# A change to a kernel

A Trainium2 kernel in raw Bass. Each change is traced through the code before it is run; then its result is given, and at the end why.

## The inputs

From the reference program:

~~~python
kernel_name = 'mk_conv_preact_d4_conv_nchw16_156f0f'
~~~

The reference program's inputs, by name, type and shape:

~~~text
x: float32 [64, 16, 128, 128]
L1_conv_weight_int8: float32 [16, 16, 3, 3]
L1_conv_scale_weight: float32 [16]
L1_conv_bias: float32 [16]
L2_conv_filter_w: float32 [16, 16, 5]
L3_conv_weight: float32 [16, 16, 3, 3]
~~~

## The kernel

This version passes the check below. Parts that the changes do not touch are left out, as marked.

~~~python
import concourse.bass as bass
from concourse import mybir
from contextlib import ExitStack
H = 128
C = 16
G = 8
CPG = C // G
RB = 8
NJ = H // RB
PW = H + 4
L = 2
EPS = 1e-5
TINY = 1e-30
MAGIC = 1.5 * 2.0 ** 23
QMAX = 127.0
XUP = 2.0 ** 8
WUP = 2.0 ** 14
SLOTS = 4
B_RING = 6
BPI = H * NJ // 512
HALO2 = [(-2, -2, 0), (-1, -1, 0), (-1, -2, 1), (RB, 1, RB - 1), (RB, 2, RB - 2), (RB + 1, 2, RB - 1)]
def conv_net(nc, x, ident, gmat, gsel, w1, w1h, w2, w2h, w3, w3h, scale_w, bias, x1d, out):
    f32 = mybir.dt.float32
    bf16 = mybir.dt.bfloat16
    f16 = mybir.dt.float16
    ALU = mybir.AluOpType
    ACT = mybir.ActivationFunctionType
    AX = mybir.AxisListType
    B = x.shape[0]
    def need(eng, sem, value):
        if not isinstance(value, int) or value > 0:
            eng.wait_ge(sem, value)
    def stand(eng, sem, value, also, count):
        eng.wait_ge(also, count)
        need(eng, sem, value)
    class Link:
        def __init__(self, eng, sem, base):
            self.eng, self.sem, self.at = eng, sem, base
        def done(self, ins):
            self.at = self.at + 1
            ins.then_inc(self.sem, 1)
            return ins
        def wait(self):
            self.eng.wait_ge(self.sem, self.at)
    def by_row(t, e):
        return t.rearrange("p (q e m) -> p e q m", e=2, m=C)[:, e, :, :]
    def images(step, first, last, turn):
        for i in range(first, last):
            step(i, i // turn, i % turn)
    keep = ExitStack()
    with keep:
        def persistent(name, shape, dt=f32):
            return keep.enter_context(nc.sbuf_tensor(name, shape, dt))
        def sem(name):
            return keep.enter_context(nc.semaphore(name))
# ... lines 56 to 70 left out
        banks = [keep.enter_context(nc.psum_tensor(f"bank{n}", [H, 512], f32)) for n in range(8)]
        FLAT = (NJ + 2) * PW
        taps = (None, 3, 5, 3)
        SK = RB - 1
        SFLAT = FLAT + 2 * RB
        kinds = (None, bf16, f16, f16)
        parts = (None, 1, 2, 2)
        mats = (None, 3, 2, 3)
        outer = (None, 6 * C, H, 6 * C)
        wt = [None] + [persistent(f"wt{l}", [H, parts[l], mats[l], H], kinds[l]) for l in (1, 2, 3)]
        wth = [None] + [persistent(f"wth{l}", [H, 2, 2, H] if l == 2 else [6 * C, parts[l], H], kinds[l])
                        for l in (1, 2, 3)]
        wf = [None] + [persistent(f"wf{l}", [H, taps[l], H]) for l in (1, 2, 3)]
        whf = [None] + [persistent(f"whf{l}", [outer[l], H]) for l in (1, 2, 3)]
        wsum = persistent("wsum", [H, H])
        wtop = [None, None] + [{k: persistent(f"w{k}{l}", [n, 1]) for k, n in (("p", H), ("1", 1), ("s", H), ("i", H), ("u", H))}
                               for l in (2, 3)]
        xn = [None] + [[persistent(f"xn{l}_{n}", [H, parts[l], FLAT], kinds[l]) for n in range(2)] for l in (1, 2, 3)]
        x1s = [persistent(f"X{n}", [H, C, H]) for n in range(2)]
        x1_in = [sem(f"x1_in{n}") for n in range(2)]
        const_loaded = sem("const_loaded")
        w_loaded = sem("w_loaded")
        W_PIECES = 3 + 2 + len(HALO2)
        w_top = sem("w_top")
        w_top_t = sem("w_top_t")
        unscale_ready = sem("unscale_ready")
        w_top_all = sem("w_top_all")
        w_chain = sem("w_chain")
        w_high = sem("w_high")
        w_split = sem("w_split")
        pads_zeroed = sem("pads_zeroed")
        ones_set = sem("ones_set")
        mem = ExitStack()
        with mem:
            def sb(name, shape, dt=f32):
                return mem.enter_context(nc.sbuf_tensor(name, shape, dt))
            X = x1s + [sb(f"X{n}", [H, C, H]) for n in range(2, SLOTS)]
            W = sb("W", [H, C, H])
            W16 = sb("W16", [H, 2, C, H], f16)
            YX = [sb(f"YX{n}", [H, C, 2 * H]) for n in range(2)]
# ... lines 111 to 113 left out
            S = sb("S", [H, C, H])
            AD = sb("AD", [H, G, CPG * H])
# ... lines 116 to 186 left out
            PADS = [(l, n) for l in (1, 2, 3) for n in range(2)]
            NORM = 4
            QUADS = C // 4
            A_FIRST, A_LAST = 1, 3
# ... lines 191 to 196 left out
            def known(i):
                return not isinstance(i, int) or 0 <= i < B
            with nc.Block() as block:
                @block.sync
                def _(sp):
                    def load(n, h, slot):
                        stand(sp, x1_stored[slot], 16 * h, const_loaded, 16 * 5)
                        stand(sp, reached, n - 3, const_loaded, 16 * 5)
                        sp.dma_start(X[slot][:, :, :], x[n, :, :, :]).then_inc(x_loaded[slot], 16)
                    def step(i, h, slot, last=False):
                        if not last:
                            load(i + 3, h + (slot + 3) // SLOTS, (slot + 3) % SLOTS)
                        stand(sp, out_ps, QUADS * (i + 1), const_loaded, 16 * 5)
                        sp.dma_start(x1d[i, :, :, 0:H].rearrange("j (r c) w -> (j r) c w", c=C),
                                     X[slot][:, :, :]).then_inc(x1_stored[slot], 16)
                    sp.dma_start(X[0][:, :, :], x[0, :, :, :]).then_inc(x_loaded[0], 16)
                    for t, s in ((idt, ident), (gm, gmat), (gs, gsel), (swt, scale_w), (bst, bias)):
                        sp.dma_start(t[:, :], s).then_inc(const_loaded, 16)
                    load(1, 0, 1)
                    load(2, 0, 2)
                    for l, body in ((1, w1), (2, w2), (3, w3)):
                        sp.dma_start(wf[l][:, :, :], body).then_inc(w_loaded, 16)
                    for l, rows in ((1, w1h), (3, w3h)):
                        sp.dma_start(whf[l][:, :], rows).then_inc(w_loaded, 16)
                    sp.wait_ge(ones_set, 4)
                    for k, (row, _, o) in enumerate(HALO2):
                        r = row % RB
                        sp.dma_start(whf[2][C * r:C * r + C, C * o:C * o + C],
                                     w2h[C * k:C * k + C, C * o:C * o + C]).then_inc(w_loaded, 16)
                    for i in range(A_FIRST):
                        step(i, i // SLOTS, i % SLOTS)
                    images(step, A_FIRST, B - A_LAST, SLOTS)
                    for i in range(B - A_LAST, B):
                        step(i, i // SLOTS, i % SLOTS, last=i + 3 >= B)
                    for n in range(SLOTS):
                        sp.wait_ge(x1_stored[n], 16 * (B // SLOTS))
                        if n < 2:
                            sp.wait_ge(reached, B - SLOTS + n + 1)
                            sp.dma_start(x1s[n][:, :, :],
                                         x1d[n, :, :, 0:H].rearrange("j p w -> p j w")).then_inc(x1_in[n], 16)
                @block.gpsimd
                def _(pool):
                    nc.gpsimd.memset(ones[:, :], 1.0).then_inc(ones_set, 1)
                    nc.gpsimd.memset(onesm[:, :], 1.0 / (2 * H)).then_inc(ones_set, 1)
                    nc.gpsimd.memset(onesv[:, :], 1.0 / (CPG * H * H)).then_inc(ones_set, 1)
                    nc.gpsimd.memset(whf[2][:, :], 0.0).then_inc(ones_set, 1)
                    nc.gpsimd.memset(wt[2][:, :, :, :], 0.0).then_inc(ones_set, 1)
                    nc.gpsimd.memset(wth[2][:, :, :, :], 0.0).then_inc(ones_set, 1)
                    def zero_pads(k):
                        l, n = PADS[k]
                        nc.gpsimd.memset(xn[l][n][:, :, :], 0.0).then_inc(pads_zeroed, 1)
                    def squares(k, n):
                        mean = m0[:, :] if k == 0 else mean1[:, n, :]
# ... lines 250 to 313 left out
                    def step(i, h, slot):
                        odd = slot % 2
                        prep, post, ahead = known(i + 1), known(i - 1), known(i + 2)
                        for q in range(QUADS):
                            sum12(i, q)
                        if post:
                            squares(1, i - 1)
                        for q in range(QUADS):
                            sum123(i, q)
                        for q in range(QUADS):
                            one_u6(i, q)
                        if ahead:
                            squares(0, i + 2)
                        if post:
                            add_eps(1, i - 1)
                        if prep:
                            first_e(i + 1, 1 - odd, 0)
                        if ahead:
                            add_eps(0, i + 2)
                        if post:
                            deviation(1, i - 1)
                        if prep:
                            first_e(i + 1, 1 - odd, 1)
                        if ahead:
                            deviation(0, i + 2)
                        if prep:
                            first_e(i + 1, 1 - odd, 2)
                            first_e(i + 1, 1 - odd, 3)
                        if ahead:
                            for q in range(QUADS):
                                lower_w(i + 2, q)
                        if 4 <= i < 4 + len(PADS):
                            zero_pads(i - 4)
# ... lines 347 to 367 left out
                def _(act):
# ... lines 369 to 392 left out
                    def copy_out(i, q, into, ps, sb, free=None):
# ... lines 394 to 396 left out
                        nc.scalar.activation(into[:, 4 * q:4 * q + 4, :],
                                             banks[q][:, :].rearrange("p (m w) -> p m w", m=4),
                                             ACT.Copy).then_inc(sb, 1)
                    def transposed(n, odd, q):
                        act.wait_ge(t_ps, 4 * n + q + 1)
                        nc.scalar.activation(YX[odd][:, 4 * q:4 * q + 4, H:2 * H],
                                             banks[4 + q % 2][:, :].rearrange("p (m w) -> p m w", m=4),
                                             ACT.Copy).then_inc(t_used, 1)
                    def upper_weights(l):
                        if l == 1:
                            act.wait_ge(w_loaded, 16 * W_PIECES)
                        else:
                            act.wait_ge(w_chain, (7, 13)[l - 2])
                        if l == 2:
                            act.wait_ge(ones_set, 6)
                            for to, of in ((wt[2], wsum), (wth[2], whf[2])):
                                for e in range(2):
                                    ins = nc.scalar.activation(by_row(to[:, 0, e, :], e), by_row(of[:, :], e), ACT.Copy)
                                ins.then_inc(w_high, 1)
                        else:
                            nc.scalar.activation(wt[l][:, 0, :, :], wf[l][:, :, :], ACT.Copy).then_inc(w_high, 1)
                            nc.scalar.activation(wth[l][:, 0, :], whf[l][:, :], ACT.Copy).then_inc(w_high, 1)
                    def upper_w(n, q):
                        if q == 0:
                            act.wait_ge(w_done, n + 1)
                            need(act, g_ps, 4 * n)
                        at = slice(4 * q, 4 * q + 4)
                        nc.scalar.activation(W16[:, 0, at, :], W[:, at, :], ACT.Copy).then_inc(w_upper, 1)
                    def normalise(n, slot, g):
                        if g == 0:
# ... lines 427 to 492 left out
                def _(dve):
# ... lines 494 to 593 left out
                    def weight_scale(l):
# ... lines 595 to 607 left out
                        else:
                            link.done(nc.vector.tensor_scalar(wf[l][:, :, :], wf[l][:, :, :], w["i"][:, 0:1], WUP,
                                                              ALU.mult, ALU.mult))
                        link.done(nc.vector.tensor_scalar(whf[l][:, :], whf[l][:, :], w["i"][0:outer[l], 0:1], WUP,
                                                          ALU.mult, ALU.mult))
                        nc.vector.tensor_scalar(w["u"][:, :], w["s"][:, :], 1.0 / (XUP * WUP), None,
                                                ALU.mult).then_inc(unscale_ready, 1)
                    def lower_weights(l):
                        dve.wait_ge(w_high, 2 * l)
                        if l == 2:
                            for to, of in ((wt[2], wsum), (wth[2], whf[2])):
                                for e in range(2):
                                    ins = nc.vector.tensor_tensor(by_row(to[:, 1, e, :], e), by_row(of[:, :], e),
                                                                  by_row(to[:, 0, e, :], e), ALU.subtract)
                                ins.then_inc(w_split, 1)
                        else:
                            nc.vector.tensor_tensor(wt[l][:, 1, :, :], wf[l][:, :, :], wt[l][:, 0, :, :],
                                                    ALU.subtract).then_inc(w_split, 1)
                            nc.vector.tensor_tensor(wth[l][:, 1, :], whf[l][:, :], wth[l][:, 0, :],
                                                    ALU.subtract).then_inc(w_split, 1)
                    def bns0(n, h, slot, g0=0, g1=G):
                        if g0 == 0:
                            dve.wait_ge(x_loaded[slot], 16 * h + 16)
                            need(dve, mean_ps[0], n)
                            need(dve, var_ps[0], n)
                        for g in range(g0, g1):
                            bn(0, slot, g)
# ... lines 635 to 751 left out
                def _(pe):
                    def mean(k, n):
                        st = (st0, st1)[k]
                        pe.wait_ge(stats[k], n + 1)
                        need(pe, var_sb[k], n)
                        if k == 0 and n > 1:
                            pe.wait_ge(c_ready, n)
                        nc.tensor.matmul(banks[6 + k][:, 0:2 * G], onesm[:, :],
                                         st[:, :, :].rearrange("p g (a b) -> p g a b", b=3)[:, :, :, 1],
                                         start=True, stop=True).then_inc(mean_ps[k], 1)
                    def var(k, n):
                        dq = small["dq"][k]
                        pe.wait_ge(dev_sq[k], n + 1)
                        nc.tensor.matmul(banks[6 + k][:, 2 * G:4 * G], onesv[:, :], dq[:, :, :], start=True,
                                         stop=True).then_inc(var_ps[k], 1)
# ... lines 767 to 919 left out
                    image_steps(pe, step)
                    pe.wait_ge(w_high, 6)
                    pe.wait_ge(w_split, 4)
                    mean(1, B - 1)
                    var(1, B - 1)
                    pe.wait_ge(top_done, 1)
                    pe.wait_ge(out_ps, QUADS * B)
                    nc.tensor.transpose(banks[0][0:1, 0:H], top[:, :], idt[:, :]).then_inc(top_t, 1)
                    pe.wait_ge(top_max, 1)
                    nc.tensor.matmul(banks[1][:, 0:1], ones[0:1, :], top1[:, :], start=True,
                                     stop=True).then_inc(top_all, 1)
        RUN = NJ * PW - (PW - H)
        HALO1 = [(-1, d, 0) for d in (-1, 0, 1)] + [(RB, d, RB - 1) for d in (-1, 0, 1)]
        HALO = (None, HALO1, HALO2, HALO1)
        with ExitStack() as mem:
            def sb(name, shape, dt=f32):
                return mem.enter_context(nc.sbuf_tensor(name, shape, dt))
            THIRD = 3
            xs = [None, x1s] + [[sb(f"x{l}_{n}", [H, NJ, H]) for n in range(k)] for l, k in ((2, 2), (3, THIRD))]
            T = sb("T", [H, NJ, H])
            xh = [None] + [None if l == 2 else [sb(f"xh{l}_{n}", [6 * C, parts[l], NJ * PW], kinds[l]) for n in range(2)]
                           for l in (1, 2, 3)]
            xk = [sb(f"xk{n}", [H, 2, SFLAT], f16) for n in range(2)]
            F = [None, None] + [sb(f"F{l}", [H, NJ, H]) for l in (2, 3)]
            bst_ = [None, None] + [sb(f"bs{l}", [H, BPI, 6]) for l in (2, 3)]
            dev = [None, None] + [sb(f"dv{l}", [H, 2 * BPI]) for l in (2, 3)]
            PART = 512 // 2
            cols = [None, None] + [{k: sb(f"{k}{l}", [H, 1]) for k in ("m", "s", "q", "ve", "sd", "ra", "rb", "r", "nb")}
                                   for l in (2, 3)]
            def padded(t, part):
                return t[:, part, :].rearrange("p (j w) -> p j w", w=PW)
            scaled_f = [None, None] + [sem(f"scaled_f{l}") for l in (2, 3)]
# ... lines 952 to 957 left out
            normed = [None] + [sem(f"normed{l}") for l in (1, 2, 3)]
            wrapped = sem("wrapped")
            wrap_chain = sem("wrap_chain")
            halo = [None] + [[sem(f"halo{l}_{n}") for n in range(2)] for l in (1, 2, 3)]
            skewed = halo[2]
            xk_zeroed = sem("xk_zeroed")
            conv_ps = [None] + [sem(f"conv_ps{l}") for l in (1, 2, 3)]
            evac = [None] + [sem(f"evac{l}") for l in (1, 2, 3)]
            bst_done = [None, None] + [sem(f"bst_done{l}") for l in (2, 3)]
            gmean = [None, None] + [sem(f"gmean{l}") for l in (2, 3)]
# ... lines 968 to 970 left out
            groot = [None, None] + [sem(f"groot{l}") for l in (2, 3)]
            gchain = [None, None] + [sem(f"gchain{l}") for l in (2, 3)]
            CH = 8
            LATE = (None, 0, 1, 3)
            STEPS = B + LATE[3]
            def there(i):
                return 0 <= i < B
            def xs_of(l, n):
                return xs[l][n % len(xs[l])]
            order = [(l, s - LATE[l], u) for s in range(STEPS) for l in (1, 3, 2) if there(s - LATE[l]) for u in range(BPI)]
            place = {piece: k for k, piece in enumerate(order)}
            def bank_of(l, n, u):
                return banks[place[l, n, u] % B_RING]
            def skew_row(eng, r, n):
                at, to = PW + L, PW + L + SK - r
                eng.dma_start(xk[n % 2][C * r:C * r + C, :, to:to + RUN],
                              xn[2][n % 2][C * r:C * r + C, :, at:at + RUN]).then_inc(skewed[n % 2], 16)
            def halo_copies(eng, l, n, above):
                for k, (row, shift, _) in enumerate(HALO[l]):
                    if (row < 0) == above:
                        r, at = row % RB, (0 if row < 0 else 2 * PW) + L + shift
                        eng.dma_start(xh[l][n % 2][C * k:C * k + C, :, 0:RUN],
                                      xn[l][n % 2][C * r:C * r + C, :, at:at + RUN]).then_inc(halo[l][n % 2], 16)
            with nc.Block() as block:
                @block.sync
                def _(sp):
                    def load(n):
                        stand(sp, evac[1], BPI * (n - 1), w_loaded, 16 * W_PIECES)
                        sp.dma_start(xs_of(1, n)[:, :, :],
                                     x1d[n, :, :, 0:H].rearrange("j p w -> p j w")).then_inc(x1_in[n % 2], 16)
                    def store(n):
                        sp.wait_ge(evac[3], BPI * (n + 1))
                        sp.dma_start(out[n, :, :, :], xs_of(3, n)[:, :, :]).then_inc(out_stored[n % THIRD], 16)
                    sp.wait_ge(normed[1], 1)
                    halo_copies(sp, 1, 0, False)
                    sp.wait_ge(xk_zeroed, 2)
                    for s in range(STEPS):
                        if there(s - 1):
                            sp.wait_ge(normed[2], s)
                            for r in range(RB):
                                skew_row(sp, r, s - 1)
                        if there(s + 2):
                            load(s + 2)
                        if there(s + 1):
                            sp.wait_ge(normed[1], s + 2)
                            halo_copies(sp, 1, s + 1, False)
                        if there(s - 3):
                            store(s - 3)
                        if there(s - 2):
                            sp.wait_ge(wrapped, 2 * (s - 1))
                            halo_copies(sp, 3, s - 2, False)
                    for k in range(THIRD):
                        sp.wait_ge(out_stored[k], 16 * len(range(k, B, THIRD)))
                @block.gpsimd
                def _(pool):
                    def lower(l, n):
                        pool.wait_ge(high[l], n + 1)
                        for a in range(0, NJ, 4):
                            ins = nc.gpsimd.tensor_tensor(padded(xn[l][n % 2], 1)[:, a + 1:a + 5, L:L + H],
                                                          F[l][:, a:a + 4, :],
                                                          padded(xn[l][n % 2], 0)[:, a + 1:a + 5, L:L + H],
                                                          ALU.subtract)
                        ins.then_inc(normed[l], 1)
                    for n in range(2):
                        nc.gpsimd.memset(xk[n][:, :, :], 0.0).then_inc(xk_zeroed, 1)
                    for s in range(STEPS):
                        if there(s - 2):
                            lower(3, s - 2)
                        if there(s):
                            lower(2, s)
                @block.scalar
                def _(act):
                    def wrap(i):
                        v = xn[3][i % 2][:, :, :].rearrange("p s (j w) -> p s j w", w=PW)
                        link = Link(act, wrap_chain, 2 * i)
                        act.wait_ge(normed[3], i + 1)
                        link.done(nc.scalar.activation(v[:, :, 1:NJ + 1, L - 1], v[:, :, 1:NJ + 1, L + H - 1],
                                                       ACT.Copy))
                        link.done(nc.scalar.activation(v[:, :, 1:NJ + 1, L + H], v[:, :, 1:NJ + 1, L], ACT.Copy))
                        link.wait()
                        nc.scalar.activation(v[:, :, 0, :], v[:, :, NJ, :], ACT.Copy).then_inc(wrapped, 1)
                        nc.scalar.activation(v[:, :, NJ + 1, :], v[:, :, 1, :], ACT.Copy).then_inc(wrapped, 1)
                    def quotients(n):
                        act.wait_ge(x1_in[n % 2], 16 * (n // 2) + 16)
                        need(act, normed[1], n)
                        nc.scalar.activation(T[:, :, :], xs_of(1, n)[:, :, :], ACT.Identity, scale=acol[:, n:n + 1],
                                             bias=ncol[:, n:n + 1]).then_inc(quotient, 1)
                    def upper(l, n):
                        act.wait_ge(scale_set[l], n + 1)
                        need(act, normed[l], n)
                        nc.scalar.activation(F[l][:, :, :], xs_of(l, n)[:, :, :], ACT.Identity, scale=cols[l]["r"][:, 0:1],
                                             bias=cols[l]["nb"][:, 0:1]).then_inc(scaled_f[l], 1)
                        act.wait_ge(scaled_f[l], n + 1)
                        nc.scalar.activation(padded(xn[l][n % 2], 0)[:, 1:NJ + 1, L:L + H], F[l][:, :, :],
                                             ACT.Copy).then_inc(high[l], 1)
                    def root(l, n):
                        act.wait_ge(gvar_sb[l], n + 1)
                        nc.scalar.activation(cols[l]["sd"][:, :], cols[l]["ve"][:, :],
                                             ACT.Sqrt).then_inc(groot[l], 1)
                    def first(n):
                        act.wait_ge(normed[1], n + 1)
                        halo_copies(act, 1, n, True)
                        nc.scalar.activation(xs_of(1, n)[:, :, :], xs_of(1, n)[:, :, :], ACT.Identity,
                                             bias=bst[:, 0:1]).then_inc(biased, 1)
                    quotients(0)
                    first(0)
                    for s in range(STEPS):
                        if there(s + 1):
                            quotients(s + 1)
                        if there(s - 2):
                            root(3, s - 2)
                            upper(3, s - 2)
                        if there(s + 1):
                            first(s + 1)
                        if there(s):
                            root(2, s)
                        if there(s - 2):
                            wrap(s - 2)
                            act.wait_ge(wrapped, 2 * (s - 1))
                            halo_copies(act, 3, s - 2, True)
                        if there(s):
                            upper(2, s)
                @block.vector
                def _(dve):
                    def clamp(n):
                        dve.wait_ge(quotient, n + 1)
                        nc.vector.tensor_scalar(T[:, :, :], T[:, :, :], QMAX, MAGIC, ALU.min, ALU.add).then_inc(clamped, 1)
                    def integers(n):
                        dve.wait_ge(clamped, n + 1)
                        nc.vector.tensor_scalar(padded(xn[1][n % 2], 0)[:, 1:NJ + 1, L:L + H], T[:, :, :], MAGIC, -QMAX,
                                                ALU.subtract, ALU.max).then_inc(normed[1], 1)
                    def residual(l, n, u):
                        at = slice(4 * u, 4 * u + 4)
# ... lines 1104 to 1193 left out
                def _(pe):
                    def bank_free(l, n, u):
                        k = place[l, n, u] - B_RING
                        if k >= 0:
                            m, i, v = order[k]
                            pe.wait_ge(evac[m], BPI * i + v + 1)
                    def conv(l, n, u):
                        bank = bank_of(l, n, u)[:, :]
                        if u == 0:
                            pe.wait_ge(normed[l], n + 1)
                            if l == 3:
                                pe.wait_ge(wrapped, 2 * n + 2)
                        bank_free(l, n, u)
                        products = [(0, 0)] if l == 1 else [(0, 0), (0, 1), (1, 0)]
                        for k in range(taps[l]):
                            at = L + k - taps[l] // 2
                            for a, b in products:
                                v = padded(xn[l][n % 2], b)[:, 4 * u + 1:4 * u + 5, at:at + H]
                                nc.tensor.matmul(bank, wt[l][:, a, k, :], v, start=(k == a == b == 0), stop=False)
                        if u == 0:
                            pe.wait_ge(halo[l][n % 2], 16 * 6 * (n // 2 + 1))
                        for a, b in products:
                            v = xh[l][n % 2][:, b, :].rearrange("p (j w) -> p j w", w=PW)[:, 4 * u:4 * u + 4, 0:H]
                            ins = nc.tensor.matmul(bank, wth[l][:, a, :], v, start=False, stop=(a, b) == products[-1])
                        ins.then_inc(conv_ps[l], 1)
                    def diagonals(n, u):
                        bank = bank_of(2, n, u)
                        if u == 0:
                            pe.wait_ge(skewed[n % 2], 16 * RB * (n // 2 + 1))
                        bank_free(2, n, u)
                        def rows(b, o, back):
                            at = (4 * u + 1) * PW + L + SK - o + back * (PW + RB)
                            return xk[n % 2][:, b, at:at + 4 * PW].rearrange("p (j w) -> p j w", w=PW)[:, :, 0:H]
                        for a, b in [(0, 0), (0, 1), (1, 0)]:
                            for e in range(2):
                                for q in range(4):
                                    nc.tensor.matmul(bank[32 * q:32 * q + 32, :], wt[2][:, a, e, 32 * q:32 * q + 32],
                                                     rows(b, 2 * q + e, 0), start=(a == b == e == 0),
                                                     stop=(a == e == 1 and q in (1, 2)))
                            for e in range(2):
                                for q, back in ((0, -1), (3, 1)):
                                    ins = nc.tensor.matmul(bank[32 * q:32 * q + 32, :], wth[2][:, a, e, 32 * q:32 * q + 32],
                                                           rows(b, 2 * q + e, back), start=False, stop=(a == e == 1))
                        ins.then_inc(conv_ps[2], 1)
                    def mean(l, n):
                        pe.wait_ge(bst_done[l], n + 1)
                        need(pe, gvar_sb[l], n)
                        nc.tensor.matmul(banks[4 + l][:, 0:1], gm[:, :], cols[l]["s"][:, :], start=True,
                                         stop=True).then_inc(gmean[l], 1)
                    def var(l, n):
                        pe.wait_ge(spread[l], n + 1)
                        nc.tensor.matmul(banks[4 + l][:, 1:2], gm[:, :], cols[l]["q"][:, :], start=True,
                                         stop=True).then_inc(gvar[l], 1)
                    for s in range(STEPS):
                        if there(s):
                            for u in range(BPI):
                                conv(1, s, u)
                        if there(s - 2):
                            mean(3, s - 2)
                        for u in range(BPI):
                            if there(s - 3):
                                conv(3, s - 3, u)
                            if there(s - 2) and u == 0:
                                var(3, s - 2)
                            if there(s):
                                if u == 1:
                                    mean(2, s)
                                if u == 3:
                                    var(2, s)
                        if there(s - 1):
                            for u in range(BPI):
                                diagonals(s - 1, u)
def kernel(x, L1_conv_weight_int8, L1_conv_scale_weight, L1_conv_bias, L2_conv_filter_w, L3_conv_weight):
    import numpy as np
    import concourse.bacc as bacc
# ... lines 1269 to 1271 left out
    B = x.shape[0]
# ... lines 1273 to 1283 left out
        for k, (row, s, o) in enumerate(rows):
            t[k, :, o, :] = w[(slice(None), slice(None)) + row_tap(row - o, s)].T
        return t.reshape(len(rows) * C, RB * C)
    def square(d, s):
        return (d + 1, s + 1) if abs(d) <= 1 else None
    def diagonal(d, s):
        return (s + 2,) if d == s else None
# ... lines 1291 to 1294 left out
    same = np.arange(RB * C) % C // CPG
    arrays = {
# ... lines 1297 to 1303 left out
        "scale_w": np.ascontiguousarray(np.tile(np.asarray(L1_conv_scale_weight), RB)[:, None]),
        "bias": np.ascontiguousarray(np.tile(np.asarray(L1_conv_bias), RB)[:, None]),
# ... lines 1306 to 1308 left out
    args = [nc.dram_tensor(f"in_{k}", a.shape, f32, kind="ExternalInput").ap() for k, a in arrays.items()]
    x1d = nc.dram_tensor("x1_scratch", (B, NJ, RB * C, H + 16), f32, kind="Internal").ap()
    out = nc.dram_tensor("out_0", (B, RB * C, NJ, H), f32, kind="ExternalOutput").ap()
# ... lines 1312 to 1316 left out
~~~

## The check

Each version is built for the chip and then run in the instruction-level simulator with its race detector on. The run must end, and the outputs must be finite and agree with the reference within bounds. A version can fail by a data race, a semaphore race, a deadlock, NaN or inf, wrong values, a read of memory that it has not written, or a refusal by the build. The simulator fills memory that was never written with NaN and refuses most reads of bytes that still belong to an earlier tile. The race detector takes semaphore waits and drains, with what follows from them, as order. Queue order serves between TensorE's matmuls and transposes, except in the row-tile case below; on another engine it does not order a compute instruction's write after an earlier compute instruction's read, whatever the distance. It also counts as data races, when nothing orders them, two engines on one PSUM bank and 32-partition quadrant, reads included; two matmuls from different row tiles of one tiling mode into one bank and quadrant; and two Pool instructions in which different Q7 cores both read or both write the same 16 partitions, the cores being counted from each operand's start partition. A wait on an engine's compute instruction covers its earlier compute instructions. Most reads of SBUF or PSUM bytes last written under another tensor's name are refused, padding included.

## Change 1, to the kernel above

~~~diff
--- before.py
+++ after.py
@@ -18,6 +18,7 @@
 SLOTS = 4
 B_RING = 6
 BPI = H * NJ // 512
+HALO1 = [(-1, d, 0) for d in (-1, 0, 1)] + [(RB, d, RB - 1) for d in (-1, 0, 1)]
 HALO2 = [(-2, -2, 0), (-1, -1, 0), (-1, -2, 1), (RB, 1, RB - 1), (RB, 2, RB - 2), (RB + 1, 2, RB - 1)]
 def conv_net(nc, x, ident, gmat, gsel, w1, w1h, w2, w2h, w3, w3h, scale_w, bias, x1d, out):
     f32 = mybir.dt.float32
@@ -76,12 +77,14 @@
         kinds = (None, bf16, f16, f16)
         parts = (None, 1, 2, 2)
         mats = (None, 3, 2, 3)
-        outer = (None, 6 * C, H, 6 * C)
+        edges = (None, [(row, d + 1, o) for row, d, o in HALO1], [(row, 0, o) for row, _, o in HALO2],
+                 [(row, d + 1, o) for row, d, o in HALO1])
+        planes = (None, 3, 1, 3)
         wt = [None] + [persistent(f"wt{l}", [H, parts[l], mats[l], H], kinds[l]) for l in (1, 2, 3)]
-        wth = [None] + [persistent(f"wth{l}", [H, 2, 2, H] if l == 2 else [6 * C, parts[l], H], kinds[l])
+        wth = [None] + [persistent(f"wth{l}", [H, 2, 2, H] if l == 2 else [H, parts[l], 3, H], kinds[l])
                         for l in (1, 2, 3)]
         wf = [None] + [persistent(f"wf{l}", [H, taps[l], H]) for l in (1, 2, 3)]
-        whf = [None] + [persistent(f"whf{l}", [outer[l], H]) for l in (1, 2, 3)]
+        whf = [None] + [persistent(f"whf{l}", [H, planes[l], H]) for l in (1, 2, 3)]
         wsum = persistent("wsum", [H, H])
         wtop = [None, None] + [{k: persistent(f"w{k}{l}", [n, 1]) for k, n in (("p", H), ("1", 1), ("s", H), ("i", H), ("u", H))}
                                for l in (2, 3)]
@@ -90,7 +93,7 @@
         x1_in = [sem(f"x1_in{n}") for n in range(2)]
         const_loaded = sem("const_loaded")
         w_loaded = sem("w_loaded")
-        W_PIECES = 3 + 2 + len(HALO2)
+        W_PIECES = 3 + sum(len(edges[l]) for l in (1, 2, 3))
         w_top = sem("w_top")
         w_top_t = sem("w_top_t")
         unscale_ready = sem("unscale_ready")
@@ -216,13 +219,12 @@
                     load(2, 0, 2)
                     for l, body in ((1, w1), (2, w2), (3, w3)):
                         sp.dma_start(wf[l][:, :, :], body).then_inc(w_loaded, 16)
-                    for l, rows in ((1, w1h), (3, w3h)):
-                        sp.dma_start(whf[l][:, :], rows).then_inc(w_loaded, 16)
-                    sp.wait_ge(ones_set, 4)
-                    for k, (row, _, o) in enumerate(HALO2):
-                        r = row % RB
-                        sp.dma_start(whf[2][C * r:C * r + C, C * o:C * o + C],
-                                     w2h[C * k:C * k + C, C * o:C * o + C]).then_inc(w_loaded, 16)
+                    sp.wait_ge(ones_set, 6)
+                    for l, rows in ((1, w1h), (2, w2h), (3, w3h)):
+                        for k, (row, plane, o) in enumerate(edges[l]):
+                            r = row % RB
+                            sp.dma_start(whf[l][C * r:C * r + C, plane, C * o:C * o + C],
+                                         rows[C * k:C * k + C, C * o:C * o + C]).then_inc(w_loaded, 16)
                     for i in range(A_FIRST):
                         step(i, i // SLOTS, i % SLOTS)
                     images(step, A_FIRST, B - A_LAST, SLOTS)
@@ -239,7 +241,8 @@
                     nc.gpsimd.memset(ones[:, :], 1.0).then_inc(ones_set, 1)
                     nc.gpsimd.memset(onesm[:, :], 1.0 / (2 * H)).then_inc(ones_set, 1)
                     nc.gpsimd.memset(onesv[:, :], 1.0 / (CPG * H * H)).then_inc(ones_set, 1)
-                    nc.gpsimd.memset(whf[2][:, :], 0.0).then_inc(ones_set, 1)
+                    for l in (1, 2, 3):
+                        nc.gpsimd.memset(whf[l][:, :, :], 0.0).then_inc(ones_set, 1)
                     nc.gpsimd.memset(wt[2][:, :, :, :], 0.0).then_inc(ones_set, 1)
                     nc.gpsimd.memset(wth[2][:, :, :, :], 0.0).then_inc(ones_set, 1)
                     def zero_pads(k):
@@ -408,14 +411,14 @@
                         else:
                             act.wait_ge(w_chain, (7, 13)[l - 2])
                         if l == 2:
-                            act.wait_ge(ones_set, 6)
-                            for to, of in ((wt[2], wsum), (wth[2], whf[2])):
+                            act.wait_ge(ones_set, 8)
+                            for to, of in ((wt[2], wsum[:, :]), (wth[2], whf[2][:, 0, :])):
                                 for e in range(2):
-                                    ins = nc.scalar.activation(by_row(to[:, 0, e, :], e), by_row(of[:, :], e), ACT.Copy)
+                                    ins = nc.scalar.activation(by_row(to[:, 0, e, :], e), by_row(of, e), ACT.Copy)
                                 ins.then_inc(w_high, 1)
                         else:
                             nc.scalar.activation(wt[l][:, 0, :, :], wf[l][:, :, :], ACT.Copy).then_inc(w_high, 1)
-                            nc.scalar.activation(wth[l][:, 0, :], whf[l][:, :], ACT.Copy).then_inc(w_high, 1)
+                            nc.scalar.activation(wth[l][:, 0, :, :], whf[l][:, :, :], ACT.Copy).then_inc(w_high, 1)
                     def upper_w(n, q):
                         if q == 0:
                             act.wait_ge(w_done, n + 1)
@@ -608,22 +611,22 @@
                         else:
                             link.done(nc.vector.tensor_scalar(wf[l][:, :, :], wf[l][:, :, :], w["i"][:, 0:1], WUP,
                                                               ALU.mult, ALU.mult))
-                        link.done(nc.vector.tensor_scalar(whf[l][:, :], whf[l][:, :], w["i"][0:outer[l], 0:1], WUP,
+                        link.done(nc.vector.tensor_scalar(whf[l][:, :, :], whf[l][:, :, :], w["i"][:, 0:1], WUP,
                                                           ALU.mult, ALU.mult))
                         nc.vector.tensor_scalar(w["u"][:, :], w["s"][:, :], 1.0 / (XUP * WUP), None,
                                                 ALU.mult).then_inc(unscale_ready, 1)
                     def lower_weights(l):
                         dve.wait_ge(w_high, 2 * l)
                         if l == 2:
-                            for to, of in ((wt[2], wsum), (wth[2], whf[2])):
+                            for to, of in ((wt[2], wsum[:, :]), (wth[2], whf[2][:, 0, :])):
                                 for e in range(2):
-                                    ins = nc.vector.tensor_tensor(by_row(to[:, 1, e, :], e), by_row(of[:, :], e),
+                                    ins = nc.vector.tensor_tensor(by_row(to[:, 1, e, :], e), by_row(of, e),
                                                                   by_row(to[:, 0, e, :], e), ALU.subtract)
                                 ins.then_inc(w_split, 1)
                         else:
                             nc.vector.tensor_tensor(wt[l][:, 1, :, :], wf[l][:, :, :], wt[l][:, 0, :, :],
                                                     ALU.subtract).then_inc(w_split, 1)
-                            nc.vector.tensor_tensor(wth[l][:, 1, :], whf[l][:, :], wth[l][:, 0, :],
+                            nc.vector.tensor_tensor(wth[l][:, 1, :, :], whf[l][:, :, :], wth[l][:, 0, :, :],
                                                     ALU.subtract).then_inc(w_split, 1)
                     def bns0(n, h, slot, g0=0, g1=G):
                         if g0 == 0:
@@ -929,16 +932,12 @@
                     nc.tensor.matmul(banks[1][:, 0:1], ones[0:1, :], top1[:, :], start=True,
                                      stop=True).then_inc(top_all, 1)
         RUN = NJ * PW - (PW - H)
-        HALO1 = [(-1, d, 0) for d in (-1, 0, 1)] + [(RB, d, RB - 1) for d in (-1, 0, 1)]
-        HALO = (None, HALO1, HALO2, HALO1)
         with ExitStack() as mem:
             def sb(name, shape, dt=f32):
                 return mem.enter_context(nc.sbuf_tensor(name, shape, dt))
             THIRD = 3
             xs = [None, x1s] + [[sb(f"x{l}_{n}", [H, NJ, H]) for n in range(k)] for l, k in ((2, 2), (3, THIRD))]
             T = sb("T", [H, NJ, H])
-            xh = [None] + [None if l == 2 else [sb(f"xh{l}_{n}", [6 * C, parts[l], NJ * PW], kinds[l]) for n in range(2)]
-                           for l in (1, 2, 3)]
             xk = [sb(f"xk{n}", [H, 2, SFLAT], f16) for n in range(2)]
             F = [None, None] + [sb(f"F{l}", [H, NJ, H]) for l in (2, 3)]
             bst_ = [None, None] + [sb(f"bs{l}", [H, BPI, 6]) for l in (2, 3)]
@@ -958,9 +957,9 @@
             normed = [None] + [sem(f"normed{l}") for l in (1, 2, 3)]
             wrapped = sem("wrapped")
             wrap_chain = sem("wrap_chain")
-            halo = [None] + [[sem(f"halo{l}_{n}") for n in range(2)] for l in (1, 2, 3)]
-            skewed = halo[2]
+            skewed = [sem(f"skewed{n}") for n in range(2)]
             xk_zeroed = sem("xk_zeroed")
+            upper_ps = sem("upper_ps")
             conv_ps = [None] + [sem(f"conv_ps{l}") for l in (1, 2, 3)]
             evac = [None] + [sem(f"evac{l}") for l in (1, 2, 3)]
             bst_done = [None, None] + [sem(f"bst_done{l}") for l in (2, 3)]
@@ -971,6 +970,7 @@
             groot = [None, None] + [sem(f"groot{l}") for l in (2, 3)]
             gchain = [None, None] + [sem(f"gchain{l}") for l in (2, 3)]
             CH = 8
+            BEHIND = 2
             LATE = (None, 0, 1, 3)
             STEPS = B + LATE[3]
             def there(i):
@@ -979,18 +979,10 @@
                 return xs[l][n % len(xs[l])]
             order = [(l, s - LATE[l], u) for s in range(STEPS) for l in (1, 3, 2) if there(s - LATE[l]) for u in range(BPI)]
             place = {piece: k for k, piece in enumerate(order)}
+            products = (None, [(0, 0)], [(0, 0), (0, 1), (1, 0)], [(0, 0), (0, 1), (1, 0)])
+            length = [None] + [len(products[l]) * mats[l] for l in (1, 2, 3)]
             def bank_of(l, n, u):
                 return banks[place[l, n, u] % B_RING]
-            def skew_row(eng, r, n):
-                at, to = PW + L, PW + L + SK - r
-                eng.dma_start(xk[n % 2][C * r:C * r + C, :, to:to + RUN],
-                              xn[2][n % 2][C * r:C * r + C, :, at:at + RUN]).then_inc(skewed[n % 2], 16)
-            def halo_copies(eng, l, n, above):
-                for k, (row, shift, _) in enumerate(HALO[l]):
-                    if (row < 0) == above:
-                        r, at = row % RB, (0 if row < 0 else 2 * PW) + L + shift
-                        eng.dma_start(xh[l][n % 2][C * k:C * k + C, :, 0:RUN],
-                                      xn[l][n % 2][C * r:C * r + C, :, at:at + RUN]).then_inc(halo[l][n % 2], 16)
             with nc.Block() as block:
                 @block.sync
                 def _(sp):
@@ -1001,24 +993,23 @@
                     def store(n):
                         sp.wait_ge(evac[3], BPI * (n + 1))
                         sp.dma_start(out[n, :, :, :], xs_of(3, n)[:, :, :]).then_inc(out_stored[n % THIRD], 16)
-                    sp.wait_ge(normed[1], 1)
-                    halo_copies(sp, 1, 0, False)
+                    def skew(n, part):
+                        for r in range(RB):
+                            at, to = PW + L, PW + L + SK - r
+                            sp.dma_start(xk[n % 2][C * r:C * r + C, part, to:to + RUN],
+                                         xn[2][n % 2][C * r:C * r + C, part, at:at + RUN]).then_inc(skewed[n % 2], 16)
                     sp.wait_ge(xk_zeroed, 2)
                     for s in range(STEPS):
-                        if there(s - 1):
-                            sp.wait_ge(normed[2], s)
-                            for r in range(RB):
-                                skew_row(sp, r, s - 1)
                         if there(s + 2):
                             load(s + 2)
-                        if there(s + 1):
-                            sp.wait_ge(normed[1], s + 2)
-                            halo_copies(sp, 1, s + 1, False)
                         if there(s - 3):
                             store(s - 3)
-                        if there(s - 2):
-                            sp.wait_ge(wrapped, 2 * (s - 1))
-                            halo_copies(sp, 3, s - 2, False)
+                        if there(s):
+                            need(sp, conv_ps[2], BPI * (s - 1))
+                            sp.wait_ge(high[2], s + 1)
+                            skew(s, 0)
+                            sp.wait_ge(normed[2], s + 1)
+                            skew(s, 1)
                     for k in range(THIRD):
                         sp.wait_ge(out_stored[k], 16 * len(range(k, B, THIRD)))
                 @block.gpsimd
@@ -1069,7 +1060,6 @@
                                              ACT.Sqrt).then_inc(groot[l], 1)
                     def first(n):
                         act.wait_ge(normed[1], n + 1)
-                        halo_copies(act, 1, n, True)
                         nc.scalar.activation(xs_of(1, n)[:, :, :], xs_of(1, n)[:, :, :], ACT.Identity,
                                              bias=bst[:, 0:1]).then_inc(biased, 1)
                     quotients(0)
@@ -1084,12 +1074,9 @@
                             first(s + 1)
                         if there(s):
                             root(2, s)
+                            upper(2, s)
                         if there(s - 2):
                             wrap(s - 2)
-                            act.wait_ge(wrapped, 2 * (s - 1))
-                            halo_copies(act, 3, s - 2, True)
-                        if there(s):
-                            upper(2, s)
                 @block.vector
                 def _(dve):
                     def clamp(n):
@@ -1197,45 +1184,40 @@
                         if k >= 0:
                             m, i, v = order[k]
                             pe.wait_ge(evac[m], BPI * i + v + 1)
-                    def conv(l, n, u):
-                        bank = bank_of(l, n, u)[:, :]
-                        if u == 0:
+                    def ready(l, n):
+                        if l == 2:
+                            pe.wait_ge(skewed[n % 2], 16 * 2 * RB * (n // 2 + 1))
+                        else:
                             pe.wait_ge(normed[l], n + 1)
                             if l == 3:
                                 pe.wait_ge(wrapped, 2 * n + 2)
-                        bank_free(l, n, u)
-                        products = [(0, 0)] if l == 1 else [(0, 0), (0, 1), (1, 0)]
-                        for k in range(taps[l]):
-                            at = L + k - taps[l] // 2
-                            for a, b in products:
-                                v = padded(xn[l][n % 2], b)[:, 4 * u + 1:4 * u + 5, at:at + H]
-                                nc.tensor.matmul(bank, wt[l][:, a, k, :], v, start=(k == a == b == 0), stop=False)
-                        if u == 0:
-                            pe.wait_ge(halo[l][n % 2], 16 * 6 * (n // 2 + 1))
-                        for a, b in products:
-                            v = xh[l][n % 2][:, b, :].rearrange("p (j w) -> p j w", w=PW)[:, 4 * u:4 * u + 4, 0:H]
-                            ins = nc.tensor.matmul(bank, wth[l][:, a, :], v, start=False, stop=(a, b) == products[-1])
-                        ins.then_inc(conv_ps[l], 1)
-                    def diagonals(n, u):
-                        bank = bank_of(2, n, u)
-                        if u == 0:
-                            pe.wait_ge(skewed[n % 2], 16 * RB * (n // 2 + 1))
-                        bank_free(2, n, u)
-                        def rows(b, o, back):
-                            at = (4 * u + 1) * PW + L + SK - o + back * (PW + RB)
-                            return xk[n % 2][:, b, at:at + 4 * PW].rearrange("p (j w) -> p j w", w=PW)[:, :, 0:H]
-                        for a, b in [(0, 0), (0, 1), (1, 0)]:
-                            for e in range(2):
-                                for q in range(4):
-                                    nc.tensor.matmul(bank[32 * q:32 * q + 32, :], wt[2][:, a, e, 32 * q:32 * q + 32],
-                                                     rows(b, 2 * q + e, 0), start=(a == b == e == 0),
-                                                     stop=(a == e == 1 and q in (1, 2)))
-                            for e in range(2):
-                                for q, back in ((0, -1), (3, 1)):
-                                    ins = nc.tensor.matmul(bank[32 * q:32 * q + 32, :], wth[2][:, a, e, 32 * q:32 * q + 32],
-                                                           rows(b, 2 * q + e, back), start=False, stop=(a == e == 1))
-                        ins.then_inc(conv_ps[2], 1)
+                    def strips(l, n, u, half, i):
+                        a, b = products[l][i // mats[l]]
+                        k = i % mats[l]
+                        if half == 0 and i == 0:
+                            if u == 0:
+                                ready(l, n)
+                            bank_free(l, n, u)
+                        bank = bank_of(l, n, u)
+                        part = slice(64 * half, 64 * half + 64)
+                        for q in range(4):
+                            back = {(1, 0): -1, (0, 3): 1}.get((half, q), 0)
+                            cols_ = slice(32 * q, 32 * q + 32)
+                            w = (wth if back else wt)[l][part, a, k, cols_]
+                            if l == 2:
+                                at = (4 * u + 1) * PW + L + SK - (2 * q + k) + back * (PW + RB)
+                                v = xk[n % 2][part, b, at:at + 4 * PW].rearrange("p (j w) -> p j w", w=PW)[:, :, 0:H]
+                            else:
+                                at = 4 * u + 1 + back
+                                v = padded(xn[l][n % 2], b)[part, at:at + 4, L + k - 1:L + k - 1 + H]
+                            ins = nc.tensor.matmul(bank[cols_, :], w, v, start=(half == i == 0),
+                                                   stop=(half == 1 and i == length[l] - 1))
+                        if half == 1 and i == length[l] - 1:
+                            ins.then_inc(conv_ps[l], 1)
+                        if half == 0 and i == length[l] - 1:
+                            ins.then_inc(upper_ps, 1)
                     def mean(l, n):
+                        finish(l - 1, n, BPI - 1)
                         pe.wait_ge(bst_done[l], n + 1)
                         need(pe, gvar_sb[l], n)
                         nc.tensor.matmul(banks[4 + l][:, 0:1], gm[:, :], cols[l]["s"][:, :], start=True,
@@ -1244,25 +1226,44 @@
                         pe.wait_ge(spread[l], n + 1)
                         nc.tensor.matmul(banks[4 + l][:, 1:2], gm[:, :], cols[l]["q"][:, :], start=True,
                                          stop=True).then_inc(gvar[l], 1)
+                    below = [0, 0]
+                    def lower_strips():
+                        k, i = below
+                        strips(*order[k], 1, i)
+                        below[:] = [k, i + 1] if i + 1 < length[order[k][0]] else [k + 1, 0]
+                    def piece(l, n, u):
+                        k = place[l, n, u]
+                        for i in range(length[l]):
+                            strips(l, n, u, 0, i)
+                            if below[0] < k - (i == 0):
+                                lower_strips()
+                        while below[0] < k - BEHIND:
+                            lower_strips()
+                    def finish(l, n, u):
+                        k = place[l, n, u]
+                        while below[0] <= k:
+                            if below[1] == 0:
+                                pe.wait_ge(upper_ps, below[0] + 1)
+                            lower_strips()
                     for s in range(STEPS):
-                        if there(s):
-                            for u in range(BPI):
-                                conv(1, s, u)
+                        for u in range(BPI):
+                            if there(s):
+                                piece(1, s, u)
                         if there(s - 2):
                             mean(3, s - 2)
                         for u in range(BPI):
                             if there(s - 3):
-                                conv(3, s - 3, u)
+                                piece(3, s - 3, u)
                             if there(s - 2) and u == 0:
                                 var(3, s - 2)
-                            if there(s):
-                                if u == 1:
-                                    mean(2, s)
-                                if u == 3:
-                                    var(2, s)
-                        if there(s - 1):
-                            for u in range(BPI):
-                                diagonals(s - 1, u)
+                            if there(s) and u == 1:
+                                mean(2, s)
+                        for u in range(BPI):
+                            if there(s - 1):
+                                piece(2, s - 1, u)
+                            if there(s) and u == 0:
+                                var(2, s)
+                    finish(*order[-1])
 def kernel(x, L1_conv_weight_int8, L1_conv_scale_weight, L1_conv_bias, L2_conv_filter_w, L3_conv_weight):
     import numpy as np
     import concourse.bacc as bacc
~~~

### Trace

1. Hunks in order.
- `HALO1` moves to module level.
- `edges` and `planes` replace `outer`. `wth[1]`, `wth[3]` become `[H, parts, 3, H]`, and `whf[l]` becomes `[H, planes[l], H]`.
- `W_PIECES` becomes 3 + 18 = 21.
- The sync queue waits `ones_set` 6, then issues 18 block loads into `whf`.
- Pool zeroes three `whf`, so `ones_set` ends at 8.
- `upper_weights`, `weight_scale` and `lower_weights` take the new shapes, with a wait of 8.
- `xh`, `halo` and the halo copies go. `skewed` becomes its own semaphore pair, and `upper_ps`, `BEHIND`, `products` and `length` are new.
- Sync skews part 0 after `high[2]` and part 1 after `normed[2]`. On ScalarE `upper(2, s)` now runs before `wrap`.
- PE: `conv` and `diagonals` become `strips` (64 contraction rows, 32 output columns), scheduled by `piece`, `lower_strips` and `finish`.

2. Weight loading. Are the `whf` zeros in place before the block loads? Pool raises `ones_set` by 3 for the constants and by 3 for `whf[1..3]`. `sp.wait_ge(ones_set, 6)` covers all three. `wt[2]` and `wth[2]` bring it to 8, which is what `upper_weights(2)` awaits. Loads number 3 bodies + 6 + 6 + 6 = 21 = `W_PIECES`. Each block writes different rows or columns: for layer 1, row -1 gives r = 7, planes 0..2, o = 0; row 8 gives r = 0, o = 7.

3. Shapes in the splits. `wth[l][:, 0, :, :]` against `whf[l][:, :, :]` is `[128, 3, 128]` on both sides. For layer 2, `whf[2][:, 0, :]` is `[128, 128]`, as `wsum[:, :]` is. The operand `w["i"][:, 0:1]` has 128 rows, matching. Parts of `weight_scale` and everything inside the partly omitted `edges`, `column_sums` and `residual` regions cannot be judged. Growth in the persistent area is 0.5 + 1 KiB for `wth` and 1 + 1 KiB for `whf`; the total cannot be formed.

4. Does half-row selection drop a term? `strips` uses `wth` only for (half 1, q 0, back -1) and (half 0, q 3, back +1). Output rows 0 and 1 take input rows up to 3 at most, so the local rows 4..7 contribute nothing there, and rows -2, -1 sit at r = 6, 7, within partitions 64..127. The mirror holds for rows 6, 7, whose halo rows are r = 0, 1. All terms survive.

5. Bounds in `xk`. The minimum index is u = 0, q = 0, k = 1, back = -1: 132 + 2 + 7 - 1 - 140 = 0. The maximum start is u = 3, q = 3, k = 0, back = 1: 13·132 + 9 - 6 + 140 = 1859, and 1859 + 528 = 2387, under `SFLAT` = 18·132 + 16 = 2392. The memsets that raise `xk_zeroed` fill the unskewed part under the same tensor name. For layers 1 and 3 the row index runs 0..17, inside the 18 padded rows.

6. Skew counts. Each image posts 2·8 DMAs of 16, so `16 * 2 * RB * (n // 2 + 1)` is exact for the image's slot. Overwriting `xk[s % 2]` waits for `conv_ps[2]` at 4(s-1), which is image s-2 complete, and `conv_ps[2]` is posted on the last lower strip. Image s-1 uses the other buffer. Closed by `need(sp, conv_ps[2], BPI * (s - 1))`.

7. Overwrites of `xn[2]` and `xn[3]`. `upper(2, s)` needs `scale_set[2]` for s, which descends from PE's `mean(2, s)`. PE issued `piece(2, s-2, ...)` before that, and its `ready` waited for all skew DMAs of s-2. `upper(3, n)` descends from `mean(3, n)`, whose `finish(2, n, 3)` has issued every lower strip up to place (2, n, 3); `order` puts layer 3 image n-2 before that. The statistics matmul follows those strips, so its completion chain comes after them. `xn[1]`'s writer wait is partly among omitted lines.

8. Progress. Can a bank wait be stuck behind an unissued lower strip? After piece k, the `while` leaves `below[0]` at k-2 or more. Piece k+1 waits for evacuation of piece k-5, whose strips have all been issued. `finish` waits for `upper_ps` at `below[0] + 1`, and at that moment the uppers are already on the queue. No cycle appears there.

9. Accumulation flags. `start=(half == i == 0)` sets it for q = 0..3, once in each quadrant's first strip. Each quadrant is its own zero region, as the Trainium skill's PSUM page states, so the four starts do not disturb each other. The remaining matmuls add.

10. Row tiles. Half 0 reads partitions 0..63 and half 1 reads 64..127; both are 64 rows by 32 columns, hence one tiling mode with row positions 0 and 64. For one piece, both halves write the same `bank[cols_, :]`. The Trainium skill's PSUM page says that different row tiles may not access the same bank at the same time, and that software must synchronise them. The order from half 0 to half 1 of one piece therefore needs a wait. Which line supplies it?

11. First trips at s = 0. `piece(1, 0, 0)`: k = 0, length 3. The tests are 0 < -1 and then 0 < 0, both false; 12 upper matmuls go to `banks[0]`, the last three-strip entry raising `upper_ps` to 1 on completion. `below` = [0, 0]; `while 0 < -2` is false.
`piece(1, 0, 1)`: k = 1. At i = 0, `strips` calls `bank_free`, with 1 - 6 < 0, so no wait; u = 1, so no `ready`. The test 0 < 0 is false. At i = 1, four uppers go to `banks[1]`, then 0 < 1 holds and `lower_strips()` issues `strips(1, 0, 0, 1, 0)`: half 1 into `banks[0]`, quadrants 0..3.

12. What lies between the last upper strip into `banks[0]` and this lower strip? Eight matmuls into `banks[1]` and no wait. The only `pe.wait_ge(upper_ps, ...)` stands inside `finish`, which first runs at `mean(2, 0)`, after all four layer-1 pieces. Could program order suffice? The TensorE page does report that matmuls start and complete in order, yet it also shows matmuls of different row groups overlapping, and the stated detector rule excludes queue order across row tiles. Distance in the queue is no semaphore edge, so the pair stays unordered.

13. A middle trip. At later pieces, `bank_free` waits for evacuation of piece k-6, which says nothing about the upper strips of k-1 or k-2. `ready` waits for other engines' work on inputs. So the lower strips issued from `piece` lack that edge in general; those begun by `finish` with `below[1] == 0` have it. At the last trip `finish(*order[-1])` has it for every piece it starts.

14. Forecast. Weights, bounds, skew counts and progress hold on the printed lines. The outstanding place is `lower_strips()` called from `piece`: row tile 64 writes `banks[0]` quadrant 0 with no semaphore after row tile 0 wrote there, already at the second piece and on every schedule. A data race between two TensorE writes in PSUM is the expected first failure. The remaining doubt is whether intervening matmuls count as separation.

Verdict before the run: it fails with a data race (chance of passing: 21 in 100).

### Result

The version failed with a data race.

~~~text
PsumBankConflict: PSUM bank conflict (core 0): PE WRITE(bank0) and the earlier PE WRITE(bank0) both use PSUM bank 0, partitions 0-31, and nothing orders them: the earlier instruction is PE instruction #12687 and engine PE is only synchronized with PE instructions through #12678. PSUM collision: two Tensor Engine matmuls from different row tiles (stationary operands at SBUF partitions 0 and 64, tiling mode 64x32) write the same PSUM bank quadrant (partitions 0-31 and 0-31) without ordering. The PE array runs different row tiles of one tiling mode concurrently; on trn2 this is NRT error 1004 (PSUM_COLLISION) at 4 or more fp32 columns per matmul and silently wrong sums at 1-2 columns.
Prior Instruction I-47758 :  PE Matmult out=[dt.float32@bank0_set:[[512, 32], [1, 512]]] in=[dt.bfloat16@xn1_0_set+135:[[2376, 64], [132, 4], [1, 128]], dt.bfloat16@wt1_set+256:[[384, 64], [1, 32]]] start_tensor_calc=False stop_tensor_calc=False tile_size=(64, 32) tile_position=(0, 0) 
Current Instruction I-47770 :  PE Matmult out=[dt.float32@bank0_set:[[512, 32], [1, 512]]] in=[dt.bfloat16@xn1_0_set+152065:[[2376, 64], [132, 4], [1, 128]], dt.bfloat16@wth1_set+24576:[[384, 64], [1, 32]]] start_tensor_calc=False stop_tensor_calc=False tile_size=(64, 32) tile_position=(64, 0) 
~~~

## Trying a fix

Steps 11 to 13 found this fault. I-47758 is the last upper strip of `piece(1, 0, 0)` for q 0; I-47770 is `strips(1, 0, 0, 1, 0)`, called from `piece`. PE is synchronised only through #12678, short of #12687. Every piece's first lower strip needs the `upper_ps` wait, whichever function calls `lower_strips`.

~~~diff
--- before.py
+++ after.py
@@ -1230,4 +1230,6 @@
                     def lower_strips():
                         k, i = below
+                        if i == 0:
+                            pe.wait_ge(upper_ps, k + 1)
                         strips(*order[k], 1, i)
                         below[:] = [k, i + 1] if i + 1 < length[order[k][0]] else [k + 1, 0]
@@ -1243,6 +1245,4 @@
                         k = place[l, n, u]
                         while below[0] <= k:
-                            if below[1] == 0:
-                                pe.wait_ge(upper_ps, below[0] + 1)
                             lower_strips()
                     for s in range(STEPS):
~~~

Each piece posts `upper_ps` once, in the order of `order`, and its first lower strip now waits for k + 1. The guards let lower strips start only after that increment is queued, so this wait cannot block itself. The remaining risk is a fault hidden so far: `mean` and `var` may stall PE while lower strips are unissued that the left-out VectorE order evacuates first. That could deadlock, but passing remains more likely. Chance of passing: 70 in 100.

The patched version deadlocked.

~~~text
DeadlockException: Deadlock detected!
simulate(): machine quiescent with 69 timeline(s) still parked — deadlock:
  core 0 I-38130: parked on SemWait { wait: SyncWait { sync_type: semaphore, id: 212, ant_name: Some("evac1"), wait_mode: sem_ge_imm, wait_value: Some(12), wait_reg: None }, receive_overhead_ns: 0 }
  core 0 I-39632: parked on SemWait { wait: SyncWait { sync_type: semaphore, id: 191, ant_name: Some("high3"), wait_mode: sem_ge_imm, wait_value: Some(1), wait_reg: None }, receive_overhead_ns: 35 }
  core 0 I-39633: parked on DeviceAcquire { device: Engine { engine: Pool, component: WAIT_STAGE }, role: OTHER, parts: DeviceParts { mask: 65535, mode: 0 } }
  core 0 I-39634: parked on DeviceAcquire { device: Engine { engine: Pool, component: WAIT_STAGE }, role: OTHER, parts: DeviceParts { mask: 65535, mode: 0 } }
[cut]
~~~

### A second try, on top of the first

The first fault is gone, and a deadlock that it hid shows in the printed part; the list is cut. `load(4)` waits for `evac1` 12, all of `(1, 2, u)`. Pool's `lower(3, 0)` waits for `high3` 1. In step 2 PE issues the uppers at places 12 to 15, but `mean(3, 0)` finishes only place 11. Place 15 has no lower strip, so `conv_ps[1]` cannot reach 12. `mean(3, 0)` and `var(3, 0)` follow with no piece between them. VectorE likely evacuates layer 1 before it supplies one of their inputs; its order is left out. The narrow `finish(l - 1, n, BPI - 1)` set this off. A repair has to issue every pending lower strip before PE waits for another engine's statistics or a new image. `var` and `ready` have the same gap.

~~~diff
--- before.py
+++ after.py
@@ -1218,5 +1218,5 @@
                             ins.then_inc(upper_ps, 1)
                     def mean(l, n):
-                        finish(l - 1, n, BPI - 1)
+                        finish()
                         pe.wait_ge(bst_done[l], n + 1)
                         need(pe, gvar_sb[l], n)
@@ -1224,8 +1224,10 @@
                                          stop=True).then_inc(gmean[l], 1)
                     def var(l, n):
+                        finish()
                         pe.wait_ge(spread[l], n + 1)
                         nc.tensor.matmul(banks[4 + l][:, 1:2], gm[:, :], cols[l]["q"][:, :], start=True,
                                          stop=True).then_inc(gvar[l], 1)
                     below = [0, 0]
+                    issued = [0]
                     def lower_strips():
                         k, i = below
@@ -1236,4 +1238,6 @@
                     def piece(l, n, u):
                         k = place[l, n, u]
+                        if u == 0:
+                            finish()
                         for i in range(length[l]):
                             strips(l, n, u, 0, i)
@@ -1242,7 +1246,7 @@
                         while below[0] < k - BEHIND:
                             lower_strips()
-                    def finish(l, n, u):
-                        k = place[l, n, u]
-                        while below[0] <= k:
+                        issued[0] = k + 1
+                    def finish():
+                        while below[0] < issued[0]:
                             lower_strips()
                     for s in range(STEPS):
@@ -1264,5 +1268,5 @@
                             if there(s) and u == 0:
                                 var(2, s)
-                    finish(*order[-1])
+                    finish()
 def kernel(x, L1_conv_weight_int8, L1_conv_scale_weight, L1_conv_bias, L2_conv_filter_w, L3_conv_weight):
     import numpy as np
~~~

Every statistics wait and every image's first piece now follows the lower strips of all issued pieces, as in the passing version, where no piece was left open. Each drained piece has its uppers queued, so `upper_ps` will arrive, and the race order stays. Inside an image the lag of up to two pieces remains against a ring of six. Left-out VectorE waits and the moved `var(2, s)` and skew order are the remaining risk; passing is likely. Chance of passing: 80 in 100.

The patched version passed the check.

The run confirms that the race and the deadlock are gone from the check; the patched version was not run on a chip. The wait in `lower_strips` cures the race. The drains order more than shown necessary and give up overlap before `mean` and `var` and at each image's first piece. "set this off" is not proven: `var` had no drain either, and the message names neither wait. "has to issue every pending lower strip", and the gap at `ready`, guess at left-out VectorE order.

## Why change 1 failed

The rule, from the check: two matmuls from different row tiles of one tiling mode into one PSUM bank and quadrant need an order, and queue order does not give it. Before the change no contraction was split into 64-row tiles, so queue order served.

The second fault has its own rule: an in-order queue must not wait for a result that depends on work which it issues only later. Before the change all matmuls of a piece were issued before PE went on to `mean` or `var`.

The Trainium skill's PSUM page confirms the hazard for row tiles that overlap. Its TensorE page has matmuls starting and completing in program order. Whether these two, with eleven matmuls between them, would overlap on a chip was not run, so harm there is unclear.

The trace in hindsight. Steps 10 to 12 decided the first failure and hold: the missing wait, the first lower strip issued from `piece`, and the matmuls in between. The result settles the doubt left in step 14: intervening matmuls do not count as separation for the checker.

Step 8 tests bank waits and `upper_ps` only. It does not follow the waits in `mean` and `var` while lower strips are still unissued, so step 14's word that progress holds reaches too far; the first try's deadlock shows that. The VectorE order behind those waits is left out. Step 7 leaves the writer of `xn[1]` partly to omitted lines. Step 3 counts `edges` among partly omitted regions, though the diff prints its assignment whole.

To carry over. When a matmul's contraction is split into row tiles that accumulate into one PSUM bank and quadrant, check on every path that issues the second tile for a semaphore wait or a drain that covers completion of the first; matmuls in between gave no order to this checker. When work is deferred in a queue, check also that no wait placed before it depends on its result.
